# A change to a kernel

A Trainium2 kernel in raw Bass. Each change is traced through the code before it is run; then its result is given, and at the end why.

## The inputs

From the reference program:

~~~python
kernel_name = 'mk_audio_tower_d1_tok_audfeat256_r4_011a84'
~~~

The reference program's inputs, by name, type and shape:

~~~text
x: float32 [8, 375, 64]
L0_tok_l_in_w: float32 [192, 64]
L0_tok_l_in_b: float32 [192]
L0_tok_l_out_w: float32 [64, 64]
L0_tok_l_out_b: float32 [64]
L0_tok_ln1_g: float32 [64]
L0_tok_ln1_b: float32 [64]
L0_tok_ff_w1: float32 [256, 64]
L0_tok_ff_b1: float32 [256]
L0_tok_ff_w2: float32 [64, 256]
L0_tok_ff_b2: float32 [64]
L0_tok_ln2_g: float32 [64]
L0_tok_ln2_b: float32 [64]
L0_tok_m_in_w: float32 [192, 64]
L0_tok_m_in_b: float32 [192]
L0_tok_m_out_w: float32 [64, 64]
L0_tok_m_out_b: float32 [64]
L0_attn_W_Q: float32 [64, 64]
L0_attn_W_K: float32 [64, 64]
L0_attn_W_V: float32 [64, 64]
L0_ffn_Wq_pk: float32 [64, 512]
L0_ffn_pk_keys: float32 [2, 64, 8, 32]
L0_ffn_Wq: float32 [64, 512]
L0_ffn_keys_table: float32 [32768, 64]
L0_ffn_values_table: float32 [32768, 64]
L0_ffn_Wo: float32 [512, 64]
~~~

## The kernel

This version passes the check below. Parts that the changes do not touch are left out, as marked.

~~~python
from contextlib import ExitStack
import concourse.bass as bass
from concourse import mybir
import numpy as np
ALU = mybir.AluOpType
ACT = mybir.ActivationFunctionType
AX = mybir.AxisListType
F32 = mybir.dt.float32
F32R = mybir.dt.float32r
F16 = mybir.dt.float16
BF16 = mybir.dt.bfloat16
B, L, D = 8, 375, 64
NPAIR = B // 2
KSIZE = 32
LOUT = L - KSIZE + 1
NF = L // 2 + 1
S = NF + 1
XCH = 3
XROWS = L // XCH
H = 8
DH = D // H
QT = ((0, 95), (95, 94))
EPS = 1e-5
TT = ((0, 128), (128, 128), (256, 88))
NT = len(TT)
# ... lines 26 to 36 left out
for _n, _w in (("dft", XCH * 2 * NF), ("pe", S), ("eye", 128), ("mean", 128), ("batch_head", 2 * H), ("rot", 128),
               ("cos", LOUT), ("sin", LOUT), ("decay", LOUT), ("causal", 128), ("sel", 2 * 8 * 128)):
# ... lines 39 to 48 left out
BIAS = {n: i for i, n in enumerate(("bq1", "bk1", "bv1", "bo1", "g1", "b1", "fb1a", "fb1b", "fb2", "g2", "b2",
                                    "bq2", "bk2", "bv2", "bo2"))}
NBIAS = len(BIAS)
def audio_tower(nc, consts, xrows, xcols, weights, biases, pkw, wq, wo, tables, out):
    with ExitStack() as ctx:
        def sb(name, shape, dt=F32):
            return ctx.enter_context(nc.sbuf_tensor(name, shape, dt))
        ps = ctx.enter_context(nc.psum_tensor("ps", [128, 8, 512], F32))
        hT = sb("hT", [128, NPAIR, LOUT])
        cst = sb("cst", [128, NCONST])
        x2T = sb("x2T", [128, NPAIR, LOUT])
        def const(name):
            return cst[:, CONST[name][0]:CONST[name][1]]
        def weight(name):
            return wts[:, WT[name][0]:WT[name][1]]
        def bias(name):
            return bia[:, BIAS[name]:BIAS[name] + 1]
        wts, bia, epst = sb("wts", [128, NWT]), sb("bia", [128, NBIAS]), sb("epst", [128, 1])
# ... lines 67 to 73 stand in the diff
                pkw, wf, sel, eyeb, causb):
    with ExitStack() as ctx:
        def sb(name, shape, dt=F32):
            return ctx.enter_context(nc.sbuf_tensor(name, shape, dt))
        def sem(name):
            return ctx.enter_context(nc.semaphore(name))
        pkw_sb = sb("pkw_sb", [DKEY, 2, H, 128])
        s_load, wf_zeroed, wf_mm, wf_ready, cast_done = sem("s_load"), sem("wf_zeroed"), sem("wf_mm"), sem("wf_ready"), sem("cast_done")
# ... lines 82 to 86 left out
        qT = sb("qT", [128, NPAIR, S])
        kT = sb("kT", [128, NPAIR, S])
        vt = sb("vt", [95, 2, NPAIR * 128])
        qz = sb("qz", [128, 2, H, S])
# ... lines 91 to 93 left out
        heads = sb("heads", [128, H])
# ... lines 95 to 110 left out
        om = sb("om", [128, NPAIR, 2 * H])
# ... lines 112 to 116 left out
        s_const, s_dft, s_sel, s_x, s_xT, s_w = sem("s_const"), sem("s_dft"), sem("s_sel"), sem("s_x"), sem("s_xT"), sem("s_w")
        dft_done, sq_done, power_done, amp_done = sem("dft_done"), sem("sq_done"), sem("power_done"), sem("amp_done")
        last_done, src_done = sem("last_done"), sem("src_done")
        qk_mm, v_mm, q_ready, k_ready, v_ready = sem("qk_mm"), sem("v_mm"), sem("q_ready"), sem("k_ready"), sem("v_ready")
        qz_ready, score_done, max_done, bo_mm = sem("qz_ready"), sem("score_done"), sem("max_done"), sem("bo_mm")
        oz_ready = sem("oz_ready")
        heads_step = sem("heads_step")
        exp_done, ptr_done, pt0_ready, pt1_ready = sem("exp_done"), sem("ptr_done"), sem("pt0_ready"), sem("pt1_ready")
        rz_ready, bo_ready, pv_done, oT_ready = sem("rz_ready"), sem("bo_ready"), sem("pv_done"), sem("oT_ready")
        proj_mm, res_done = sem("proj_mm"), sem("res_done")
        mean_mm, cen_done, sqr_done, var_mm, rstd_done, norm_done, ln_done = (
            sem("mean_mm"), sem("cen_done"), sem("sqr_done"), sem("var_mm"), sem("rstd_done"), sem("norm_done"), sem("ln_done"))
        ff1_mm, relu_done, ff2_mm = sem("ff1_mm"), sem("relu_done"), sem("ff2_mm")
        kv2_mm, q2_mm, kv2_ready, q2_ready, q2z_ready = sem("kv2_mm"), sem("q2_mm"), sem("kv2_ready"), sem("q2_ready"), sem("q2z_ready")
        s2_mm, soft2, p2_mm, p2T_ready, o2_mm, om_done, o2_ready, tau_mm = (
            sem("s2_mm"), sem("soft2"), sem("p2_mm"), sem("p2T_ready"), sem("o2_mm"), sem("om_done"), sem("o2_ready"), sem("tau_mm"))
        plus_done, tau_step, win_step, tsum_step, mix_done = sem("plus_done"), sem("tau_step"), sem("win_step"), sem("tsum_step"), sem("mix_done")
        zero_done, vz_zeroed, vz_ready, log_done = sem("zero_done"), sem("vz_zeroed"), sem("vz_ready"), sem("log_done")
        AHEAD = {pt0_ready: 1, pt1_ready: 1, pv_done: 1, oz_ready: 1, oT_ready: 2}
        two = [slice(0, 2), slice(2, 4)]
        def bank2(b, width=S):
            return ps[:, b, 0:2 * width].rearrange("p (a s) -> p a s", a=2)
        with nc.Block() as block:
# ... lines 140 to 155 left out
            def _(pool):
# ... lines 157 to 162 left out
                for par in range(2):
                    for kt in range(2):
                        for hf in range(2):
                            c0 = 32 - 32 * hf
                            nc.gpsimd.memset(head_blocks(95, par, kt, hf)[:, :, :, c0:c0 + DH], 1.0).then_inc(vz_zeroed, 1)
                def feed_values(p):
                    for kt, (k0, kn) in enumerate(QT):
                        v = vt[0:kn, kt, 128 * p:128 * p + 128]
                        for hf in range(2):
                            c0 = 32 * hf
                            nc.gpsimd.tensor_copy(head_blocks(kn, p % 2, kt, hf)[:, :, :, c0:c0 + DH],
# ... lines 174 to 189 left out
                        feed_values(p + 1)
                    for qt in range(2):
                        divide_by_sums(p, qt)
                pool.wait_ge(oT_ready, 2 * NPAIR + 2)
                pool.wait_ge(s_sel, 16)
# ... lines 195 to 201 stand in the diff
                    for g in range(2):
                        pe.wait_ge(ready, n_ready + g)
                        nc.tensor.matmul(ps[:, g, 0:2 * S], const("mean"), x[:, two[g], :], start=True, stop=True).then_inc(mean_mm, 1)
                    for g in range(2):
                        pe.wait_ge(sqr_done, 2 * k + g + 1)
                        nc.tensor.matmul(ps[:, 2 + g, 0:2 * S], const("mean"), sqr[:, two[g], :], start=True, stop=True).then_inc(var_mm, 1)
# ... lines 208 to 210 left out
                for p in range(NPAIR):
                    for c in range(XCH):
                        mm = nc.tensor.matmul(ps[:, p, 0:2 * NF], xr[:, c, 128 * p:128 * p + 128],
                                              const("dft")[0:XROWS, 2 * NF * c:2 * NF * (c + 1)],
# ... lines 215 to 222 left out
                for kt, (k0, kn) in enumerate(QT):
# ... lines 224 to 239 left out
                def keep_busy(bank, count):
                    for _ in range(count):
                        nc.tensor.matmul(ps[:, bank, 0:2 * S], weight("q1"), src[:, two[0], :], start=True, stop=True)
                def turn_probabilities(k):
# ... lines 244 to 247 left out
                    for kt, (k0, kn) in enumerate(QT):
                        for g in range(4):
                            mm = nc.tensor.transpose(ps[0:kn, 4 + kt, 95 * g:95 * g + n],
                                                     P[0:n, t % 2, g, k0:k0 + kn], const("eye")[0:n, 0:n])
                    mm.then_inc(ptr_done, 1)
                def values(k):
# ... lines 254 to 258 left out
                    for kt, (k0, kn) in enumerate(QT):
# ... lines 260 to 287 left out
                for g in range(2):
# ... lines 289 to 293 left out
                    nc.tensor.matmul(ps[:, g, 0:2 * S], const("mean"), x1[:, two[g], :], start=True, stop=True).then_inc(mean_mm, 1)
                    if g == 0:
                        keep_busy(5, 3)
                for g in range(2):
                    pe.wait_ge(sqr_done, g + 1)
                    nc.tensor.matmul(ps[:, 2 + g, 0:2 * S], const("mean"), sqr[:, two[g], :], start=True, stop=True).then_inc(var_mm, 1)
                keep_busy(6, 4)
                for g in range(2):
                    for hf in range(2):
                        for b2 in range(2):
                            if b2 == 0 and hf == 0:
                                pe.wait_ge(ln_done, g + 1)
                            bank = (4 * b2 + 2 * hf + g + 4) % 8
# ... lines 307 to 352 left out
            def _(act):
# ... lines 354 to 370 left out
                for g in range(2):
                    act.wait_ge(qk_mm, g + 1)
                    nc.scalar.activation(qT[:, two[g], :], bank2(4 + g), ACT.Identity, bias=bias("bq1")).then_inc(q_ready, 1)
                act.wait_ge(v_mm, 2)
                nc.scalar.activation(vt[0:95, :, :], ps[0:95, 0:2, :], ACT.Copy).then_inc(v_ready, 1)
# ... lines 376 to 386 left out
                def copy_turned(k):
                    act.wait_ge(ptr_done, k + 1)
                    nc.scalar.activation(PT[:, k % 2, 1, :], ps[0:95, 5, 0:380], ACT.Copy).then_inc(pt1_ready, 1)
# ... lines 390 to 421 left out
                for kt in range(2):
                    nc.scalar.activation(vt[0:QT[kt][1], kt, :], ps[0:QT[kt][1], kt, :], ACT.Copy).then_inc(kv2_ready, 1)
# ... lines 424 to 431 left out
                for k in range(2):
                    act.wait_ge(wf_mm, k + 1)
                    fused = ps[0:64, k, :].rearrange("p (h x) -> p h x", h=H)
                    nc.scalar.activation(wf[0:64, 0, 0:H, k, :], fused, ACT.Copy).then_inc(wf_ready, 1)
                    nc.scalar.activation(wf[64:128, 1, 0:H, k, :], fused, ACT.Copy).then_inc(wf_ready, 1)
            @block.vector
            def _(dve):
# ... lines 439 to 451 left out
                V.memset(wf[64:128, 0, :, :, :], 0.0).then_inc(wf_zeroed, 1)
                V.memset(wf[0:64, 0, H, :, :], 0.0).then_inc(wf_zeroed, 1)
                V.memset(wf[0:64, 1, :, :, :], 0.0).then_inc(wf_zeroed, 1)
                V.memset(wf[64:128, 1, H, :, :], 0.0).then_inc(wf_zeroed, 1)
# ... lines 456 to 461 left out
                V.tensor_tensor(src[:, :, :], src[:, :, :], const("pe")[:, None, :].to_broadcast([128, NPAIR, S]), ALU.add).then_inc(src_done, 1)
# ... lines 463 to 483 left out
                V.tensor_tensor(heads[:, :], const("batch_head")[:, 0:H], const("batch_head")[:, H:2 * H], ALU.add).then_inc(heads_step, 1)
# ... lines 485 to 521 left out
                V.tensor_tensor(q2z[:, :, 0:2 * H], q2[:, :, None].to_broadcast([128, NPAIR, 2 * H]),
                                const("batch_head")[:, None, :].to_broadcast([128, NPAIR, 2 * H]), ALU.mult).then_inc(q2z_ready, 1)
# ... lines 524 to 535 left out
                V.tensor_tensor(om[:, :, :], ps[:, 5, 0:2 * H * NPAIR].rearrange("p (a h) -> p a h", a=NPAIR),
                                const("batch_head")[:, None, :].to_broadcast([128, NPAIR, 2 * H]), ALU.mult).then_inc(om_done, 1)
# ... lines 538 to 576 left out
def retention_and_keys(nc, ps, hT, x2T, epst, cst, const, weight, wf, sel, eyeb, causb, wq, wo, tables, out):
    with ExitStack() as ctx:
        def sb(name, shape, dt=F32):
            return ctx.enter_context(nc.sbuf_tensor("k_" + name, shape, dt))
        def sem(name):
            return ctx.enter_context(nc.semaphore("k_" + name))
# ... lines 583 to 591 left out
        LEAD = 5
        MID0, MID1 = 6, 7
        tab = sb("tab", [128, 2, NCH, 128])
        tab_high = sb("tab_high", [128, 2, 2 * NSPLIT, 128], F32R)
        tab_low = sb("tab_low", [128, 2, 2 * NSPLIT, 128], F32R)
# ... lines 597 to 603 stand in the diff
        cand = sb("cand", [128, NT, NCAND])
        rc = sb("rc", [128, NT, NCAND])
        fin = sb("fin", [128, NT, TOPK])
        small = sb("small", [128, 5, NT])
        MX, AM, FLOOR, DT, EDT = range(5)
        off = sb("off", [128, NT])
        ecs = sb("ecs", [128, NT, NCAND])
        zs = sb("zs", [128, NT])
        gain = sb("gain", [128, 2, NT])
        aS = sb("aS", [128, NT, 5, 32])
        spl = sb("spl", [128, NT, 5, 2, 32], F16)
# ... lines 615 to 620 left out
        kv = sb("kv", [128, LOUT])
        vw = sb("vw", [128, NT, D])
        qT = sb("qT", [128, 2, LOUT])
        qs = sb("qs", [64, LOUT])
        P = cst[:, CONST["cos"][0]:CONST["decay"][1]].rearrange("p (t s) -> p t s", t=NT)
        nmax = sb("nmax", [128, NT])
        zz = sb("zz", [128, NT])
        rz = sb("rz", [128, NT])
        PT = cst[:, CONST["sel"][0]:CONST["sel"][0] + NT * LOUT].rearrange("p (t s) -> p t s", t=NT)
# ... lines 630 to 635 left out
        rv = y[:, :, :, :].rearrange("p b t d -> p (b t d)").rearrange("p (t n) -> p t n", t=NT)
# ... lines 637 to 639 left out
        s_tab, tab_high_ready, tab_low_ready = [sem("s_tab0"), sem("s_tab1")], sem("tab_high_ready"), sem("tab_low_ready")
        high_done, low_done = sem("high_done"), sem("low_done")
        s_wo, s_out, passed = sem("s_wo"), sem("s_out"), sem("passed")
        zeroed, bank_zeroed, y_mm0, y_ready0 = sem("zeroed"), sem("bank_zeroed"), sem("y_mm0"), sem("y_ready0")
        mean_mm, cen_done, sqr_done, var_mm, log_done, rlog_done, ln_done = (
            sem("r_mean_mm"), sem("r_cen"), sem("r_sqr"), sem("r_var_mm"), sem("r_log"), sem("r_rstd"), sem("r_ln"))
        raw_mm, raw_ready, rot_mm, cos_done, sin_done, rot_ready = (
            sem("r_raw_mm"), sem("r_raw_ready"), sem("r_rot_mm"), sem("r_cos"), sem("r_sin"), sem("r_rot"))
        v_mm, v_ready, score_mm, dec_ready, ret_mm, ret_done = (
            sem("r_v_mm"), sem("r_v_ready"), sem("r_score_mm"), sem("r_dec"), sem("r_ret_mm"), sem("r_ret"))
        xs_ready, sim_mm, sim_ready, top_step, cand_step, mx_ready, floor_step, thr_step, rel_ready, ecs_ready, z_step, z_done, rz_z, gain_ready = (
            sem("xs_ready"), sem("sim_mm"), sem("sim_ready"), sem("top_step"), sem("cand_step"), sem("mx_ready"), sem("floor_step"), sem("thr_step"), sem("rel_ready"),
            sem("ecs_ready"), sem("z_step"), sem("z_done"), sem("rz_z"), sem("gain_ready"))
        a_ready, clamped, low_step, high_ready, x_even, x_odd = (
            sem("a_ready"), sem("clamped"), sem("low_step"), sem("high_ready"), sem("x_even"), sem("x_odd"))
        log_mm, e_done, w_done, main_done = sem("log_mm"), sem("e_done"), sem("w_done"), sem("main_done")
        q_second, qs_ready = sem("q_second"), sem("qs_ready")
        gains_mm, gains_ready, kv_ready, vw_mm, vw_ready, q_mm, qT_ready = (
            sem("gains_mm"), sem("gains_ready"), sem("kv_ready"), sem("vw_mm"), sem("vw_ready"), sem("q_mm"), sem("qT_ready"))
        s_mm, nmax_done, p_done, rz_ready, pn_ready, pt_mm, pt_ready, pt1_ready = (
            sem("s_mm"), sem("nmax_done"), sem("p_done"), sem("prz_ready"), sem("pn_ready"), sem("ppt_mm"),
            sem("ppt_ready"), sem("pt1_ready"))
        y_mm, y_done = sem("y_mm"), sem("y_done")
        AHEAD = {q_mm: 1, gain_ready: 1, main_done: 8, y_done: 1}
        def ahead(s):
            return AHEAD[s]
        def wait_alone(eng, s, value):
            eng.wait_ge(s, value)
            eng.sem_inc(passed, 1)
        def split_at(d):
            return SPLITS.index(d)
# ... lines 671 to 673 left out
        def part_of(t, slot, pair, half):
            if isinstance(pair, int):
                at = (2 * pair + half) * NPART
                return t[:, slot, at:at + NPART, :]
            return t[:, slot, bass.ds(pair * (2 * NPART) + half * NPART, NPART), :]
        def rows_of(slot, pair, half):
            first = FIRST_ROW[half]
            if isinstance(pair, int):
                return tab[:, slot, 8 * pair + first:8 * pair + first + NPART, :]
# ... lines 683 to 688 stand in the diff
            with eng.Fori(0, H // 2) as hh:
                for slot in range(2):
                    body.head(hh, slot)
                    with eng.Fori(0, NPAIR) as pair:
                        for par in range(2):
                            g = hh * 8 + pair + 4 * slot
                            i = hh * 16 + pair * 2 + (8 * slot + par)
                            body.item(i, slot, par, g, pair)
        with nc.Block() as block:
            @block.sync
            def _(sync):
                def load(slot, head):
                    if isinstance(head, int):
                        t, q = tables[head], wq[:, head, :]
                    else:
                        t = tables[bass.ds(head, 1)].rearrange("a p c d -> p (a c) d")
                        q = wq[:, bass.ds(head, 1), :].rearrange("p a d -> p (a d)")
                    sync.dma_start(tab[:, slot, :, :], t).then_inc(s_tab[slot], 16)
                    sync.dma_start(wqh[0:64, slot, 64:128], q).then_inc(s_tab[slot], 16)
                    sync.dma_start(wqh[64:128, slot, 0:64], q).then_inc(s_tab[slot], 16)
                for s, n in AHEAD.items():
                    sync.sem_inc(s, n)
# ... lines 711 to 717 stand in the diff
                    wait_alone(sync, low_step, n + 1)
                    for odd, done in ((0, x_even), (1, x_odd)):
                        for t, (t0, m) in enumerate(TT):
                            rows = -(-m // 16) * 16
                            sync.dma_start_transpose(X[:, par, odd::2, t0:t0 + rows],
# ... lines 723 to 725 left out
                class Body:
                    @staticmethod
                    def head(hh, slot):
                        wait_alone(sync, main_done, hh * (16 * NDC) + (8 * NDC * slot + ahead(main_done)))
                        wait_alone(sync, q_mm, hh * 8 + (4 * slot + ahead(q_mm)))
                        load(1 - slot, (hh * 2 + (slot + 1)) % H)
                    @staticmethod
# ... lines 733 to 746 stand in the diff
            @block.tensor
            def _(pe):
                mm_, tr_ = nc.tensor.matmul, nc.tensor.transpose
                eye = const("eye")
                for p in range(NPAIR):
                    nc.tensor.matmul(ps[:, p, 0:LOUT], const("mean"), hT[:, p, :], start=True, stop=True).then_inc(mean_mm, 1)
                for p in range(NPAIR):
                    pe.wait_ge(sqr_done, p + 1)
                    nc.tensor.matmul(ps[:, 4 + p, 0:LOUT], const("mean"), sqr[:, p, :], start=True, stop=True).then_inc(var_mm, 1)
                def second_mean(p):
# ... lines 757 to 759 left out
                    nc.tensor.matmul(ps[:, 4, 0:LOUT], const("mean"), hT[:, p, :], start=True, stop=True).then_inc(mean_mm, 1)
                def second_variance(p):
                    pe.wait_ge(sqr_done, NPAIR + p + 1)
                    if p == 1:
                        pe.wait_ge(sim_ready, 1)
                    if p > 1:
                        pe.wait_ge(log_done, NPAIR + p)
                    nc.tensor.matmul(ps[:, 5, 0:LOUT], const("mean"), sqr[:, p, :], start=True, stop=True).then_inc(var_mm, 1)
                for w in range(2):
                    for p in range(NPAIR):
# ... lines 770 to 772 left out
                        nc.tensor.matmul(ps[:, 4 * w + p, 0:LOUT], weight(("rq", "rk")[w]), x2T[:, p, :],
                                         start=True, stop=True).then_inc(raw_mm, 1)
                for w in range(2):
                    for p in range(NPAIR):
                        pe.wait_ge(raw_ready, NPAIR * w + p + 1)
                        nc.tensor.matmul(ps[:, 4 * w + p, 0:LOUT], const("rot"), raw[:, w, p, :],
                                         start=True, stop=True).then_inc(rot_mm, 1)
                for t, (t0, n) in enumerate(TT):
                    pe.wait_ge(sin_done, t + 1)
                    for p in range(NPAIR):
                        mm = nc.tensor.matmul(ps[0:n, t, 128 * p:128 * p + 128], x2T[:, p, t0:t0 + n], weight("rv"),
                                              start=True, stop=True)
                    mm.then_inc(v_mm, 1)
                def retention_scores(p):
                    pe.wait_ge(rot_ready, NPAIR + p + 1)
                    if p == 0:
                        pe.wait_ge(v_ready, NT)
                        pe.wait_ge(sin_done, 2 * NPAIR)
                    for t, (t0, n) in enumerate(TT):
                        if p > 0 and t < 2:
                            pe.wait_ge(dec_ready, 2 * NT * (p - 1) + (2, 6)[t])
                        for b2 in range(2):
                            rows = slice(64 * b2, 64 * b2 + 64)
                            mm = nc.tensor.matmul(ps[0:n, 2 * b2 + SBANK[t], SCOL[t]:SCOL[t] + LOUT - t0], rqk[rows, 1, p, t0:t0 + n],
                                                  rqk[rows, 0, p, t0:LOUT], start=True, stop=True)
                            if t != 1:
                                mm.then_inc(score_mm, 1)
                def mix(p):
                    if p >= 2:
                        pe.wait_ge(ret_done, p - 1)
                    for t, (t0, n) in enumerate(TT):
                        pe.wait_ge(dec_ready, 2 * NT * p + 2 * t + 2)
                        for b2 in range(2):
                            mm = nc.tensor.matmul(ps[64 * b2:64 * b2 + 64, 6 + p % 2, t0:LOUT],
                                                  rv[0:n, t, 128 * p + 64 * b2:128 * p + 64 * b2 + 64],
                                                  dec[p % 2][0:n, b2, DCOL[t]:DCOL[t] + LOUT - t0], start=(t == 0), stop=(t == NT - 1))
                    mm.then_inc(ret_mm, 1)
                retention_scores(0)
                retention_scores(1)
                mix(0)
                retention_scores(2)
                second_mean(0)
                mix(1)
# ... lines 816 to 829 stand in the diff
                        c = 2 * d + k
                        mm = mm_(ps[:, 2 * (d % 2) + k, 0:LOUT], sel[:, (c // 8) % 2, c % 8, :], X[:, par, c // 8, 0:LOUT], start=True, stop=True)
                    mm.then_inc(log_mm, 1)
                def table_sum(i, slot, par, d):
                    sums = ps[:, 4 + par, 0:LOUT]
                    if d not in SPLITS:
                        at = 8 * WINDOW[d // 4] + 2 * (d % 4)
                        pe.wait_ge(w_done, i * NDC + (d + 1))
                        for k in range(2):
                            mm = mm_(sums, tab[:, slot, at + k, :], W[:, d % RING, k, :], start=(d == 0 and k == 0),
                                     stop=(d == NDC - 1 and k == 1))
                    else:
# ... lines 842 to 844 left out
                        for k in range(2):
                            for t in (tab_high, tab_low):
                                mm_(sums, t[:, slot, at + k, :], W_high[:, q % SPLIT_RING, k, :],
                                    start=(d == 0 and k == 0 and t is tab_high), stop=False)
                        pe.wait_ge(low_done, i * NSPLIT + (q + 1))
                        for k in range(2):
                            mm = mm_(sums, tab_high[:, slot, at + k, :], W_low[:, q % SPLIT_RING, k, :], start=False,
                                     stop=(d == NDC - 1 and k == 1))
                    mm.then_inc(main_done, 1)
                def spread_gains(i, pj):
                    pe.wait_ge(y_done, i + ahead(y_done))
                    pe.wait_ge(gain_ready, i + ahead(gain_ready))
                    for t, (t0, m) in enumerate(TT):
                        mm = tr_(ps[:, MID1, t0:t0 + m], gain[0:m, pj, t:t + 1].to_broadcast([m, 128]), eye[0:m, 0:m])
                    mm.then_inc(gains_mm, 1)
                def queries(i, slot, pair, pj):
# ... lines 861 to 873 stand in the diff
                        if not isinstance(pairs, int):
# ... lines 875 to 889 stand in the diff
                            if t >= kt:
                                mm = tr_(ps[0:kn, bank, c0 + t0 - k0:c0 + t0 - k0 + m], P[0:m, t, k0:k0 + kn], eye[0:m, 0:m])
                    mm.then_inc(pt_mm, 1)
                def attention_output(i):
                    pe.wait_ge(pt_ready, i + 1)
                    pe.wait_ge(pt1_ready, i + 1)
                    for t, (t0, m) in enumerate(TT):
                        for kt, (k0, kn) in enumerate(TT[:t + 1]):
                            mm = mm_(ps[0:m, MID1, 64 * t:64 * t + 64], PT[0:kn, kt, t0 - k0:t0 - k0 + m], vw[0:kn, kt, :],
                                     start=(kt == 0), stop=(kt == t))
                    mm.then_inc(y_mm, 1)
                pe.wait_ge(ln_done, NPAIR + 1)
# ... lines 902 to 912 stand in the diff
                for t, (t0, m) in enumerate(TT):
                    for p in range(NPAIR):
                        mm = tr_(ps[0:m, t, 128 * p:128 * p + 128], hT[:, p, t0:t0 + m], eye)
                    mm.then_inc(y_mm0, 1)
# ... lines 917 to 924 left out
                pe.wait_ge(y_ready0, NT)
# ... lines 926 to 934 left out
                class Body:
                    @staticmethod
                    def head(hh, slot):
# ... lines 938 to 940 left out
                    def item(i, slot, par, g, pair):
                        nj = 1 - par
                        for d in range(NDC):
# ... lines 944 to 946 left out
                            else:
# ... lines 948 to 951 left out
                                log_weights(i + 1, nj, d + LEAD - NDC)
                            table_sum(i, slot, par, d)
                            if d == 1:
                                spread_gains(i, nj)
# ... lines 956 to 966 stand in the diff
                                attention_output(i)
# ... lines 968 to 975 stand in the diff
            def _(act):
                A = nc.scalar.activation
                def squares(k, p):
                    act.wait_ge(cen_done, NPAIR * k + p + 1)
                    A(sqr[:, p, :], cen[:, p, :], ACT.Square).then_inc(sqr_done, 1)
                def logarithm(k, p):
                    act.wait_ge(var_mm, NPAIR * k + p + 1)
                    A(rstd[:, p, :], ps[:, 5 if k else 4 + p, 0:LOUT], ACT.Ln, bias=epst[:, :]).then_inc(log_done, 1)
                def deviation(k, p):
                    act.wait_ge(log_done, NPAIR * k + p + 1)
                    A(rstd[:, p, :], rstd[:, p, :], ACT.Exp, scale=-0.5).then_inc(rlog_done, 1)
# ... lines 987 to 992 left out
                for w in range(2):
                    for p in range(NPAIR):
                        act.wait_ge(raw_mm, NPAIR * w + p + 1)
                        A(raw[:, w, p, :], ps[:, 4 * w + p, 0:LOUT], ACT.Copy).then_inc(raw_ready, 1)
                for t, (t0, n) in enumerate(TT):
                    act.wait_ge(v_mm, t + 1)
                    A(rv[0:n, t, :], ps[0:n, t, :], ACT.Copy).then_inc(v_ready, 1)
                def copy_similarities(n):
                    act.wait_ge(sim_mm, n + 1)
                    if not isinstance(n, int) or n > 0:
                        act.wait_ge(a_ready, n * 2)
                    A(sS[:, 0:2, :, :], ps[:, sim_bank(n), 0:256], ACT.Copy)
                    A(sS[0:88, 2, :, :], ps[0:88, sim_bank(n), 256:384], ACT.Copy).then_inc(sim_ready, 1)
                def candidate_weights(n):
                    act.wait_ge(rel_ready, n + 1)
                    A(ecs[:, :, :], ecs[:, :, :], ACT.Exp)
                    act.wait_ge(thr_step, n * 2 + 2)
                    A(small[:, EDT, :], small[:, DT, :], ACT.Exp).then_inc(ecs_ready, 1)
                def high_part(n):
                    act.wait_ge(clamped, n * 2 + 2)
                    if not isinstance(n, int):
                        act.wait_ge(x_even, n * 48)
                        act.wait_ge(x_odd, n * 48)
                    A(spl[:, :, :, 0, :], aS[:, :, :, :], ACT.Copy).then_inc(high_ready, 1)
                def exponentials(i, d):
                    act.wait_ge(main_done, i * NDC + (d - RING + 1 + ahead(main_done)))
                    act.wait_ge(log_mm, i * NDC + (d + 1))
                    A(W[:, d % RING, :, :], ps[:, 2 * (d % 2):2 * (d % 2) + 2, 0:LOUT], ACT.Exp).then_inc(e_done, 1)
                def weights_high(i, d):
                    act.wait_ge(main_done, i * NDC + (split_before(d, SPLIT_RING) + 1 + ahead(main_done)))
                    act.wait_ge(w_done, i * NDC + (d + 1))
                    A(W_high[:, split_at(d) % SPLIT_RING, :, :], W[:, d % RING, :, :], ACT.Copy).then_inc(high_done, 1)
                def table_high(slot, loads, pair, half):
                    act.wait_ge(s_tab[slot], loads * 48)
                    o, rows = part_of(tab_high, slot, pair, half), rows_of(slot, pair, half)
                    A(o, rows, ACT.Copy).then_inc(tab_high_ready, 1)
                def copy_gains(i):
                    act.wait_ge(gains_mm, i + 1)
# ... lines 1031 to 1038 stand in the diff
                def probabilities(i, pj, t):
                    act.wait_ge(nmax_done, i * 3 + 3)
                    m, (bank, c0) = TT[t][1], score_area(t, pj)
                    A(P[0:m, t, 0:TT[t][0] + m], ps[0:m, bank, c0:c0 + TT[t][0] + m], ACT.Exp, bias=nmax[0:m, t:t + 1],
                      accum_out=zz[0:m, t:t + 1]).then_inc(p_done, 1)
                def copy_turned_probabilities(i):
                    act.wait_ge(pt_mm, i + 1)
                    A(PT[:, 0, :], ps[:, MID1, 0:LOUT], ACT.Copy)
                    A(PT[0:88, 2, 0:88], ps[0:88, MID1, LOUT:LOUT + 88], ACT.Copy).then_inc(pt_ready, 1)
                for pair in range(NPAIR):
                    for half in range(2):
                        table_high(0, 1, pair, half)
# ... lines 1051 to 1064 left out
                for t, (t0, m) in enumerate(TT):
                    act.wait_ge(y_mm0, t + 1)
                    A(y[0:m, :, t, :], ps[0:m, t, :].rearrange("p (b d) -> p b d", b=B), ACT.Copy).then_inc(y_ready0, 1)
# ... lines 1068 to 1076 left out
                class Body:
                    @staticmethod
                    def head(hh, slot):
                        pass
                    @staticmethod
                    def item(i, slot, par, g, pair):
                        nj = 1 - par
                        for d in range(NDC):
# ... lines 1085 to 1093 left out
                            if d == 2:
                                copy_gains(i)
                            if d == 5:
                                candidate_weights(i + 1)
                            if d == 6:
# ... lines 1099 to 1108 stand in the diff
                                copy_turned_probabilities(i)
                            if d == 11:
                                table_high(1 - slot, i // 16 + (1 + slot), pair, par)
                rounds(act, Body)
                n = H * B
                copy_gains(n)
                copy_projected_values(n)
                for t in range(NT):
                    probabilities(n, 1, t)
                copy_turned_probabilities(n)
                act.wait_ge(y_done, n + 1 + ahead(y_done))
                for t, (t0, m) in enumerate(TT):
                    act.dma_start(out[:, t0:t0 + m, :].rearrange("b t d -> t b d"), y[0:m, :, t, :]).then_inc(s_out, 16)
                act.wait_ge(s_out, 16 * NT)
            @block.gpsimd
            def _(pool):
                G = nc.gpsimd
                G.memset(qT[:, :, :], 0.0).then_inc(zeroed, 1)
# ... lines 1127 to 1130 left out
                for w in range(2):
                    for p in range(NPAIR):
# ... lines 1133 to 1135 left out
                        nc.gpsimd.tensor_tensor(rcos[:, p, :], raw[:, w, p, :], const("cos"), ALU.mult).then_inc(cos_done, 1)
                def centre(n, a, o):
                    G.tensor_tensor(aS[:, :, a:4:2, :], sS[:, :, a, :].rearrange("p t (u j) -> p t u j", u=2),
                                    o.to_broadcast([128, NT, 2, 32]), ALU.subtract).then_inc(a_ready, 1)
# ... lines 1140 to 1144 left out
                def candidates(n):
                    pool.wait_ge(top_step, n * STEPS + 18)
                    pool.wait_ge(z_done, n)
                    for c, lo, hi, k in ((0, 0, 4, 16), (64, 4, 16, 3)):
                        G.tensor_tensor(cand[:, :, c:c + (hi - lo) * k].rearrange("p t (a b) -> p t a b", b=k),
                                        top[:, :, 1, lo:hi, None].to_broadcast([128, NT, hi - lo, k]),
                                        top[:, :, 0, None, 0:k].to_broadcast([128, NT, hi - lo, k]), ALU.add).then_inc(cand_step, 1)
# ... lines 1152 to 1155 left out
                def relative_sums(n):
                    pool.wait_ge(top_step, n * STEPS + 22)
                    G.tensor_tensor(ecs[:, :, :], cand[:, :, :], fin[:, :, 0:1].to_broadcast([128, NT, NCAND]), ALU.subtract).then_inc(rel_ready, 1)
# ... lines 1159 to 1185 left out
                def table_low(slot, head, pair, half):
                    pool.wait_ge(tab_high_ready, head * 8 + (pair * 2 + (half + 1)))
                    G.tensor_tensor(part_of(tab_low, slot, pair, half), rows_of(slot, pair, half),
                                    part_of(tab_high, slot, pair, half).bitcast(F32), ALU.subtract).then_inc(tab_low_ready, 1)
# ... lines 1190 to 1207 left out
                class Body:
                    @staticmethod
                    def head(hh, slot):
# ... lines 1211 to 1240 left out
            def _(dve):
# ... lines 1242 to 1245 left out
                V.memset(wos[64:128, :, :], 0.0).then_inc(zeroed, 1)
# ... lines 1247 to 1249 left out
                def normed(k, p):
                    dve.wait_ge(rlog_done, NPAIR * k + p + 1)
                    V.tensor_tensor(x2T[:, p, :], cen[:, p, :], rstd[:, p, :], ALU.mult).then_inc(ln_done, 1)
# ... lines 1253 to 1256 left out
                for w in range(2):
                    for p in range(NPAIR):
                        dve.wait_ge(rot_mm, NPAIR * w + p + 1)
                        dve.wait_ge(cos_done, NPAIR * w + p + 1)
                        V.tensor_tensor(raw[:, w, p, :], ps[:, 4 * w + p, 0:LOUT], const("sin"), ALU.mult).then_inc(sin_done, 1)
                        dve.wait_ge(sin_done, NPAIR * w + p + 1)
                        V.tensor_tensor(rqk[:, w, p, :], raw[:, w, p, :], rcos[:, p, :], ALU.add).then_inc(rot_ready, 1)
                def decay(p):
                    if p >= 2:
                        dve.wait_ge(ret_mm, p - 1)
                    for t, (t0, n) in enumerate(TT):
                        for b2 in range(2):
                            dve.wait_ge(score_mm, 4 * p + (b2 + 1 if t == 0 else 4))
                            V.tensor_tensor(dec[p % 2][0:n, b2, DCOL[t]:DCOL[t] + LOUT - t0],
                                            ps[0:n, 2 * b2 + SBANK[t], SCOL[t]:SCOL[t] + LOUT - t0],
                                            const("decay")[0:n, 0:LOUT - t0], ALU.mult).then_inc(dec_ready, 1)
# ... lines 1273 to 1284 left out
                def halves_max(n, second):
                    if second:
                        wait_alone(dve, top_step, n * STEPS + 12)
                    else:
                        wait_alone(dve, sim_ready, n + 1)
# ... lines 1290 to 1329 left out
                def scale_sums(i, pj):
                    dve.wait_ge(gains_ready, i + 1)
                    dve.wait_ge(main_done, i * NDC + ahead(main_done))
                    V.tensor_tensor(kv[:, :], ps[:, 4 + pj, 0:LOUT], gains[:, :], ALU.mult).then_inc(kv_ready, 1)
# ... lines 1334 to 1337 left out
                def row_max(i, pj):
                    dve.wait_ge(s_mm, i + 1)
                    for t, (t0, m) in enumerate(TT):
                        bank, c0 = score_area(t, pj)
                        V.tensor_reduce(nmax[0:m, t:t + 1], ps[0:m, bank, c0:c0 + t0 + m], AX.X, ALU.max, negate=True).then_inc(nmax_done, 1)
# ... lines 1343 to 1345 left out
                def copy_turned_probabilities(i, pj):
                    dve.wait_ge(pt_mm, i + 1)
                    V.tensor_copy(PT[:, 1, 0:216], ps[:, 4 + pj, 0:216]).then_inc(pt1_ready, 1)
                def add_output(i, b):
                    dve.wait_ge(y_mm, i + 1)
                    for t, (t0, m) in enumerate(TT):
                        o = y[0:m, b, t, :] if isinstance(b, int) else y[0:m, bass.ds(b, 1), t, :].rearrange("p a d -> p (a d)")
                        a = V.scalar_tensor_tensor(o, ps[0:m, MID1, 64 * t:64 * t + 64], rz[0:m, t:t + 1], o, ALU.mult, ALU.add)
                    a.then_inc(y_done, 1)
                dve.wait_ge(zeroed, 9)
                def chosen(n):
                    dve.wait_ge(mx_ready, n + 1)
                    for t in range(NT):
# ... lines 1359 to 1384 left out
                class Body:
                    @staticmethod
                    def head(hh, slot):
                        pass
                    @staticmethod
                    def item(i, slot, par, g, pair):
                        nj = 1 - par
                        for d in range(NDC):
                            if d == 9:
                                row_max(i, nj)
# ... lines 1395 to 1405 left out
                                threshold(i + 1)
                            if d == 4:
                                scale_sums(i, nj)
                            if d == 6:
# ... lines 1410 to 1416 stand in the diff
                                softmax_sum(i + 1)
                            if d == 11:
                                halves_drop(i + 2, 1)
                                row_sum(i)
                            if d == 12:
                                copy_turned_probabilities(i, nj)
                            if d == 13:
                                halves_max(i + 2, True)
                            if d == 14:
                                largest_score(i + 2)
                                add_output(i, pair * 2 if par else ((pair + 3) % 4) * 2 + 1)
                rounds(dve, Body)
                n = H * B
# ... lines 1430 to 1434 left out
def _constants():
# ... lines 1436 to 1452 left out
    put("batch_head", (p[:, None] // DH == np.arange(2 * H)[None, :]).astype(np.float32))
# ... lines 1454 to 1463 left out
    put("causal", np.where(p[None, :] > p[:, None], -1.0e30, 0.0).astype(np.float32))
# ... lines 1465 to 1524 left out
~~~

## The check

Each version is built for the chip and then run in the instruction-level simulator with its race detector on. The run must end, and the outputs must be finite and agree with the reference within bounds. A version can fail by a data race, a semaphore race, a deadlock, NaN or inf, wrong values, a read of memory that it has not written, or a refusal by the build. The simulator fills memory that was never written with NaN and refuses most reads of bytes that still belong to an earlier tile.

## Change 1, to the kernel above

~~~diff
--- before.py
+++ after.py
@@ -67,7 +67,7 @@
         wf = sb("wf", [128, 2, H + 1, 2, NKEY])
         sel = sb("sel", [128, 2, 8, 128], F16)
         eyeb = sb("eyeb", [128, 128], BF16)
-        causb = sb("causb", [128, 128], BF16)
+        causb = sb("causb", [128, 384], BF16)
         token_mixer(nc, ps, hT, const, weight, bias, epst, cst, wts, bia, consts, xrows, xcols, weights, biases, pkw, wf, sel, eyeb, causb)
         retention_and_keys(nc, ps, hT, x2T, epst, cst, const, weight, wf, sel, eyeb, causb, wq, wo, tables, out)
 def token_mixer(nc, ps, hT, const, weight, bias, epst, cst, wts, bia, consts, xrows, xcols, weights, biases,
@@ -195,7 +195,8 @@
                 pool.wait_ge(s_const, 16)
                 nc.gpsimd.tensor_copy(sel[:, :, :, :].rearrange("p w c m -> p (w c m)"), const("sel")).then_inc(cast_done, 1)
                 nc.gpsimd.tensor_copy(eyeb[:, :], const("eye")).then_inc(cast_done, 1)
-                nc.gpsimd.tensor_copy(causb[:, :], const("causal")).then_inc(cast_done, 1)
+                nc.gpsimd.memset(causb[:, 0:256], 0.0).then_inc(cast_done, 1)
+                nc.gpsimd.tensor_copy(causb[:, 256:384], const("causal")).then_inc(cast_done, 1)
             @block.tensor
             def _(pe):
                 def layer_norm(k, x, ready, n_ready, n):
@@ -597,7 +598,7 @@
         wqh = sb("wqh", [128, 2, 128])
         wos = sb("wos", [128, H, D])
         y = sb("y", [128, B, NT, D])
-        xs = sb("xs", [128, LOUT])
+        xs = sb("xs", [64, 2, LOUT])
         sS = sb("sS", [128, NT, 2, NKEY])
         rp = sb("rp", [128, NT, 2, NKEY])
         top = sb("top", [128, NT, 2, TOPK])
@@ -683,6 +684,8 @@
             return tab[:, slot, bass.ds(pair * 8 + first, NPART), :]
         def score_area(t, pj):
             return ((4 + pj, 0), (4 + pj, 128), (MID1, 0))[t]
+        def value_area(t):
+            return ((MID0, NT * 128), (MID0, NT * 128 + 64), (MID1, LOUT))[t]
         def sim_bank(n):
             return 5 if isinstance(n, int) and n == 0 else MID0
         def rounds(eng, body):
@@ -711,7 +714,8 @@
                 load(0, 0)
                 sync.dma_start(wos[0:64, :, :], wo).then_inc(s_wo, 16)
                 sync.wait_ge(ln_done, NPAIR + 2)
-                sync.dma_start(xs[:, :], x2T[:, 1, :]).then_inc(xs_ready, 16)
+                for par in range(2):
+                    sync.dma_start(xs[:, par, :], x2T[64 * par:64 * par + 64, 1, :]).then_inc(xs_ready, 16)
                 sync.wait_ge(zeroed, 9)
                 sync.dma_start(qT[64:128, 1, :], qs[:, :]).then_inc(q_second, 16)
                 def turn_scores(n, par):
@@ -733,14 +737,15 @@
                     def item(i, slot, par, g, pair):
                         if par == 1:
                             wait_alone(sync, sim_mm, i + 3)
-                            sync.dma_start(xs[:, :], x2T[:, bass.ds((pair + 2) % NPAIR, 1), :].rearrange("p a s -> p (a s)")).then_inc(xs_ready, 16)
+                            for b in range(2):
+                                sync.dma_start(xs[:, b, :], x2T[64 * b:64 * b + 64, bass.ds((pair + 2) % NPAIR, 1), :].rearrange("p a s -> p (a s)")).then_inc(xs_ready, 16)
                         turn_scores(i + 1, 1 - par)
                         if par == 0:
                             wait_alone(sync, s_mm, i + 1)
                             wait_alone(sync, qs_ready, g + 1)
                             sync.dma_start(qT[64:128, 1, :], qs[:, :]).then_inc(q_second, 16)
                 rounds(sync, Body)
-                sync.wait_ge(xs_ready, 16 * (H * NPAIR + 1))
+                sync.wait_ge(xs_ready, 32 * (H * NPAIR + 1))
                 sync.wait_ge(q_second, 16 * (H * NPAIR + 1))
                 sync.wait_ge(x_even, 48 * (H * B + 1))
                 sync.wait_ge(x_odd, 48 * (H * B + 1))
@@ -816,14 +821,9 @@
                 second_variance(0)
                 retention_scores(3)
                 mix(2)
-                def similarities(n, par, head, g=None):
-                    if g is not None:
-                        pe.wait_ge(sim_ready, n)
-                        wait_alone(pe, xs_ready, g * 16 + 16)
+                def first_similarities(n):
                     for t, (t0, m) in enumerate(TT):
-                        rhs = wf[:, par, head, :, :] if isinstance(head, int) else \
-                            wf[:, par, bass.ds(head, 1), :, :].rearrange("p a b k -> p (a b) k")
-                        mm = mm_(ps[0:m, sim_bank(n), 128 * t:128 * t + 128], (x2T[:, 0, :] if g is None else xs)[:, t0:t0 + m], rhs, start=True, stop=True)
+                        mm = mm_(ps[0:m, sim_bank(n), 128 * t:128 * t + 128], x2T[:, 0, t0:t0 + m], wf[:, n, 0, :, :], start=True, stop=True)
                     mm.then_inc(sim_mm, 1)
                 def log_weights(i, par, d):
                     for k in range(2):
@@ -861,13 +861,24 @@
                     wait_alone(pe, kv_ready, i + 1)
                     mm_(ps[:, 4 + pj, 0:LOUT], wqh[:, slot, :], x2T[:, bass.ds(pair, 1), :].rearrange("p a s -> p (a s)"),
                         start=True, stop=True).then_inc(q_mm, 1)
-                def project_values(i, head):
-                    wait_alone(pe, kv_ready, i + 1)
-                    rhs = wos[:, head, :] if isinstance(head, int) else wos[:, bass.ds(head, 1), :].rearrange("p a d -> p (a d)")
-                    for t, (t0, m) in enumerate(TT):
-                        mm = mm_(ps[0:m, MID1, 64 * t:64 * t + 64], kv[:, t0:t0 + m], rhs, start=True, stop=True)
-                    mm.then_inc(vw_mm, 1)
-                def attention_scores(i, pj, pairs):
+                def project_values(t, head):
+                    t0, m = TT[t]
+                    bank, c0 = value_area(t)
+                    rhs = wos[0:64, head, :] if isinstance(head, int) else wos[0:64, bass.ds(head, 1), :].rearrange("p a d -> p (a d)")
+                    return mm_(ps[0:m, bank, c0:c0 + 64], kv[0:64, t0:t0 + m], rhs, start=(bank == MID0), stop=(bank == MID0))
+                def causal_mask(t, pj):
+                    t0, m = TT[t]
+                    bank, c0 = score_area(t, pj)
+                    mm_(ps[0:m, bank, c0:c0 + t0 + m], eyeb[0:m, 0:m], causb[0:m, 256 - t0:256 + m], start=(t != 1), stop=False)
+                def key_scores(t, pj):
+                    t0, m = TT[t]
+                    bank, c0 = score_area(t, pj)
+                    return mm_(ps[0:m, bank, c0:c0 + t0 + m], qT[64:128, pj, t0:t0 + m], kv[64:128, 0:t0 + m], start=False, stop=(t > 0))
+                def similarities(t, par, head):
+                    t0, m = TT[t]
+                    return mm_(ps[0:m, MID0, 128 * t:128 * t + 128], xs[:, par, t0:t0 + m],
+                               wf[0:64, 0, bass.ds(head, 1), :, :].rearrange("p a b k -> p (a b) k"), start=True, stop=True)
+                def attention_scores(i, pj, pairs, head, following=None):
                     if pj == 0:
                         pe.wait_ge(qT_ready, pairs + 1)
                     else:
@@ -875,15 +886,25 @@
                             pe.wait_ge(qT_ready, pairs + 1)
                             pe.wait_ge(qs_ready, pairs + 1)
                         pe.wait_ge(q_second, pairs * 16 + 16)
-                    wait_alone(pe, vw_ready, i + 1)
-                    for t, (t0, m) in enumerate(TT):
-                        keys = t0 + m
-                        bank, c0 = score_area(t, pj)
-                        mm_(ps[0:m, bank, c0:c0 + keys], qT[:, pj, t0:t0 + m], kv[:, 0:keys], start=True, stop=False)
-                        mm = mm_(ps[0:m, bank, c0 + t0:c0 + keys], eyeb[0:m, 0:m], causb[0:m, 0:m], start=False, stop=True)
-                    mm.then_inc(s_mm, 1)
+                    if following is not None:
+                        pe.wait_ge(sim_ready, i + 2)
+                        wait_alone(pe, xs_ready, pairs * 32 + 32)
+                    wait_alone(pe, kv_ready, i + 1)
+                    for t in range(NT):
+                        causal_mask(t, pj)
+                    key_scores(0, pj)
+                    project_values(2, head)
+                    key_scores(1, pj)
+                    project_values(0, head)
+                    project_values(1, head).then_inc(vw_mm, 1)
+                    key_scores(2, pj).then_inc(s_mm, 1)
+                    if following is not None:
+                        for t in range(NT):
+                            mm = similarities(t, *following)
+                        mm.then_inc(sim_mm, 1)
                 def turn_probabilities(i, pj):
                     pe.wait_ge(p_done, i * 3 + 3)
+                    pe.wait_ge(vw_ready, i + 1)
                     for kt, (k0, kn) in enumerate(TT):
                         bank, c0 = ((MID1, 0), (4 + pj, 0), (MID1, LOUT))[kt]
                         for t, (t0, m) in enumerate(TT):
@@ -902,11 +923,11 @@
                 def keep_busy(count):
                     for _ in range(count):
                         mm_(ps[:, 3, 0:LOUT], const("mean"), x2T[:, 0, :], start=True, stop=True)
-                similarities(0, 0, 0)
+                first_similarities(0)
                 mix(3)
                 pe.wait_ge(zeroed, 9)
                 pe.wait_ge(ret_done, 3)
-                similarities(1, 1, 0)
+                first_similarities(1)
                 keep_busy(3)
                 second_mean(1)
                 pe.wait_ge(ret_done, NPAIR)
@@ -956,11 +977,8 @@
                             if d == 5:
                                 if par == 0:
                                     queries(i, slot, pair, nj)
-                                project_values(i, g // 4 if par else ((g + 31) // 4) % 8)
-                            if d == 6:
-                                similarities(i + 2, par, (g + 1) // 4, g)
                             if d == 7:
-                                attention_scores(i, nj, g)
+                                attention_scores(i, nj, g, g // 4 if par else ((g + 31) // 4) % 8, (par, (g + 1) // 4))
                             if d == 11:
                                 turn_probabilities(i, nj)
                             if d == 13:
@@ -968,8 +986,7 @@
                 rounds(pe, Body)
                 n = H * B
                 spread_gains(n, 1)
-                project_values(n, H - 1)
-                attention_scores(n, 1, H * NPAIR)
+                attention_scores(n, 1, H * NPAIR, H - 1)
                 turn_probabilities(n, 1)
                 attention_output(n)
             @block.scalar
@@ -1031,8 +1048,9 @@
                     A(gains[:, :], ps[:, MID1, 0:LOUT], ACT.Copy).then_inc(gains_ready, 1)
                 def copy_projected_values(i):
                     act.wait_ge(vw_mm, i + 1)
-                    A(vw[:, 0:2, :], ps[:, MID1, 0:128], ACT.Copy)
-                    A(vw[0:88, 2, :], ps[0:88, MID1, 128:192], ACT.Copy).then_inc(vw_ready, 1)
+                    act.wait_ge(nmax_done, i * 3 + 3)
+                    A(vw[:, 0:2, :], ps[:, MID0, NT * 128:NT * 128 + 128], ACT.Copy)
+                    A(vw[0:88, 2, :], ps[0:88, MID1, LOUT:LOUT + 64], ACT.Copy).then_inc(vw_ready, 1)
                 def copy_queries(g):
                     act.wait_ge(q_mm, g + (1 + ahead(q_mm)))
                     A(qT[64:128, 0, :], ps[64:128, 5, 0:LOUT], ACT.Copy, scale=D ** -0.5).then_inc(qT_ready, 1)
@@ -1099,10 +1117,10 @@
                                 high_part(i + 1)
                                 if par == 0:
                                     copy_queries(g)
-                                copy_projected_values(i)
-                            if d == 7:
+                            if d == 8:
                                 copy_similarities(i + 2)
                             if d == 9:
+                                copy_projected_values(i)
                                 for t in range(NT):
                                     probabilities(i, nj, t)
                             if d == 12:
@@ -1410,7 +1428,7 @@
                                 if par == 0:
                                     copy_second_queries(g)
                                 chosen(i + 1)
-                            if d == 8:
+                            if d == 9:
                                 halves_max(i + 2, False)
                             if d == 10:
                                 halves_drop(i + 2, 0)
~~~

### Trace

1. Hunks in order.
 - `causb` grows to [128, 384] BF16.
 - Pool zeroes `causb[:, 0:256]` and casts the mask into 256:384, so `cast_done` gets four increments.
 - `xs` becomes [64, 2, LOUT].
 - `value_area` adds MID0 columns 384 and 448 and MID1 column 344.
 - Sync loads `xs` by two DMAs; the final `xs_ready` wait becomes 32*(H*NPAIR+1).
 - PE: `first_similarities` replaces the unrolled calls. `attention_scores` now holds masks, key scores, values and similarities at d == 7. `turn_probabilities` gains a wait on `vw_ready`. The tail follows suit.
 - ACT: `copy_projected_values` reads MID0 and MID1, also waits on `nmax_done`, and moves to d == 9; `copy_similarities` moves to d == 8.
 - DVE: `halves_max(i + 2, False)` moves to d == 9.

2. Mask contents. `causb[0:m, 256 - t0:256 + m]` gives columns 256:384 for t=0 (128 wide), 128:384 for t=1 (256 wide) and 0:344 for t=2. The first t0 columns are zero and the rest is the causal block, and each width equals t0+m. With `eyeb[0:m, 0:m]` stationary, the output is the mask itself. Both operands are BF16, and 344 columns fit one bank. Every column of `causb` is written by the memset or the copy.

3. Is `causb` complete before use? Writer and reader stand in two different functions, each with its own `nc.Block()`. No printed line waits on `cast_done`; a wait in the omitted lines cannot be judged. The new increment is on the same Pool queue as the others, and no printed count depends on three. This stays a residual doubt, not a finding.

4. Accumulation bits in bank 4+pj. `causal_mask(0)` has start=True over 128 partitions. The Trainium skill's PSUM page says such a matmul clears the bits of the whole 2 KiB bank in the quadrants it writes. `causal_mask(1)` with start=False into 128:384 then finds clear bits and overwrites. `key_scores(0)` (0:128) and `key_scores(1)` (128:384) come later with start=False and add. `stop` is False on the first and True on the last; by the same page the last-flag has no effect on hardware. The result is mask plus scores, as wanted.

5. Bits in MID1. `causal_mask(2)` has start=True on 88 rows, so quadrants 0 to 2 are cleared and columns 0:344 set. `project_values(2)` writes 344:408 on the same 88 rows with start=False (`bank == MID0` is false): clear bits, so it overwrites. `key_scores(2)` then adds into 0:344. The ranges are disjoint and no second start falls between them. In MID0 each value and similarity matmul has start=True, but none of them accumulates, and clearing bits leaves data intact.

6. Operand halves. `project_values` now contracts `kv[0:64]` with `wos[0:64]`; the dropped half met `V.memset(wos[64:128, :, :], 0.0)`. `key_scores` contracts rows 64:128 of `qT` and `kv`; the dropped half met `G.memset(qT[:, :, :], 0.0)`, since all printed writes of `qT` go to 64:128. Both matmul operands start at the same partition, 0 or 64.

7. Similarities. Formerly par=1 used `wf[:, 1, ...]`, zero in rows 0:64 and equal to `fused` in 64:128. The same `fused` is copied to `wf[0:64, 0, 0:H, k, :]`. Now `xs[:, 1, :]` holds x rows 64:128 at partitions 0:64, so `wf[0:64, 0, head]` is the right partner. At g=31, head=(31+1)//4=8=H, which `V.memset(wf[0:64, 0, H, :, :], 0.0)` fills. `first_similarities(0)` and `(1)` reproduce the old calls with `wf[:, n, 0, :, :]`.

8. `xs_ready` counts. Two initial DMAs give 32; g=0 waits `pairs * 32 + 32` = 32. Item 1 (par=1, g=0) waits `sim_mm` >= 4, which is two first sets plus items 0 and 1, then issues two more DMAs, giving 64 for g=1. At g=31 PE waits 1024; the final DMAs bring 1056 = 32*33, sync's last wait. Two DMAs do share the semaphore, but only their full sum is awaited, and the next two start only after PE has consumed it. Both halves of `xs` have been read by then.

9. Different row tiles. The skill's PSUM page warns of two TensorE writes from different row tiles into one bank at once. The order is key 0 (bank 4+pj), value 2 (MID1), key 1 (4+pj), values 0 and 1 (MID0), key 2 (MID1), similarities (MID0). Neighbours from different halves always hit different banks. The only same-bank pair across halves is value 2 and key 2. Matmuls start in program order; value 0 uses the same rows as value 2, so it streams after it, and value 1 after value 0, and key 2 starts no earlier than value 1. The masks use 128 or 88 rows, overlapping both halves, so they precede the key and value matmuls in the array.

10. MID0 between engines. Could ACT read values at 384:512 while PE writes similarities into the same bank? `nmax_done` alone does not prevent this, because similarities follow `s_mm`. But ACT runs `copy_similarities(i + 2)` at d == 8 first, and that waits `sim_mm` >= i+3, the last similarity. ACT's queue is in order, so the value read comes after. The next PE writes to MID0 come in item i+1, after PE's wait `vw_ready` >= i+1 in `turn_probabilities(i)`. In the tail there are no similarities, and the earlier copies precede `vw_ready` of item 255.

11. MID1 and bank 4+pj. `causal_mask(2)` overwrites the spread gains; `kv_ready` follows `gains_ready`, so ACT has read them. For pj=1 the query in bank 5 is guarded by `qT_ready` and `qs_ready`; for pj=0, bank 4's sums are guarded by `kv_ready`. ACT's read of value 2 in MID1 waits `nmax_done` >= 3i+3, so DVE's `row_max` and PE's `key_scores(2)` are over. The transposes that overwrite column 344 wait `vw_ready`, which closes that write-after-read.

12. Reuse of `vw` and `kv`. `copy_projected_values(i + 1)` waits `vw_mm` >= i+2, after `attention_output(i)` in PE order. `scale_sums(i + 1)` follows `row_max(i)`, which waited `s_mm`, after all reads of `kv`.

13. Cycles? PE d=7 needs `sim_ready` i+2 (previous item, or two prologue copies for i=0), `xs_ready` and `kv_ready` (DVE d=4). ACT d=8 needs PE d=7, the same one-step distance as the former 7 on 6. DVE d=9 runs `row_max` before `halves_max`; neither feeds ACT d=8. ACT d=9 needs `nmax_done`, which `probabilities` already needed. PE d=11 needs `vw_ready` from ACT d=9. Sync's xs reload in odd items now waits for PE d=7 rather than d=6; the turned `X` is first needed at d=11, since d+LEAD must reach NDC=16. No circle appears.

14. Tail and space. The tail calls `attention_scores(n, 1, H * NPAIR, H - 1)` with no similarities; ACT waits `vw_mm` 257 and `nmax_done` 771. DVE's tail lines are left out. SBUF grows by 512 + 1376 bytes per partition; the total cannot be formed.

15. Weighing. No certain fault was found. The riskiest new access is ACT's read of MID0 columns 384:512 beside the similarities, closed by `act.wait_ge(sim_mm, n + 1)` run earlier on the same queue. What remains is the unseen use of `cast_done`, a possible race in the row-tile interleaving, and space. The forecast is that the check is passed.

Verdict before the run: it passes the check (chance of passing: 82 in 100).

### Result

The version failed with a data race.

~~~text
PsumBankConflict: PSUM bank conflict (core 0): PE WRITE(ps) and the earlier PE WRITE(ps) both use PSUM bank 7, partitions 0-31, and nothing orders them: the earlier instruction is PE instruction #951 and engine PE is only synchronized with PE instructions through #936. PSUM collision: two Tensor Engine matmuls from different row tiles (stationary operands at SBUF partitions 0 and 64, tiling mode 64x128) write the same PSUM bank quadrant (partitions 0-87 and 0-87) without ordering. The PE array runs different row tiles of one tiling mode concurrently; on trn2 this is NRT error 1004 (PSUM_COLLISION) at 4 or more fp32 columns per matmul and silently wrong sums at 1-2 columns.
Prior Instruction I-2433 :  PE Matmult out=[dt.float32@ps_set+3928:[[4096, 88], [1, 64]]] in=[dt.float32@k_wos_set:R[PE_tmp_2431][[512, 64], [1, 64]], dt.float32@k_kv_set+256:[[344, 64], [1, 88]]] start_tensor_calc=False stop_tensor_calc=False tile_size=(64, 128) tile_position=(0, 0) 
Current Instruction I-2437 :  PE Matmult out=[dt.float32@ps_set+3584:[[4096, 88], [1, 344]]] in=[dt.float32@k_kv_set+22016:[[344, 64], [1, 344]], dt.float32@k_qT_set+44632:[[688, 64], [1, 88]]] start_tensor_calc=False stop_tensor_calc=True tile_size=(64, 128) tile_position=(64, 0)  update:S[k_s_mm]++1
~~~

## Trying a fix

The prior instruction is `project_values(2, head)`: offset 3928 = 7*512 + 344, 88 rows, `kv` and `wos` partitions 0:64. The current one is `key_scores(2, pj)`: offset 3584 = 7*512, 344 columns, `kv` and `qT` partitions 64:128. Change 1 placed these two row tiles in MID1. Step 9 names the pair but takes program order as enough; row tiles run concurrently, and the intervening key 1 and values 0 and 1 supply no wait. The columns differ, but the bank and quadrants do not. The repair can order value 2 before key 2. `project_values(1, head)` already increments `vw_mm` after value 2 in PE order, so waiting there keeps the layout and needs no semaphore. The other printed pairs across halves use different banks.

~~~diff
--- before.py
+++ after.py
@@ -898,4 +898,5 @@
                     project_values(0, head)
                     project_values(1, head).then_inc(vw_mm, 1)
+                    pe.wait_ge(vw_mm, i + 1)
                     key_scores(2, pj).then_inc(s_mm, 1)
                     if following is not None:
~~~

`vw_mm` rises once per item, so i + 1 is reached only when value 1, and with it value 2, has completed; key 2 then has bank 7 to itself. The awaited increment stands earlier on the same queue, so no deadlock arises, and the tail count 257 also fits. No space or increment is added. The remaining risk is a later fault hidden by this early stop, or the detector not crediting value 2 through value 1. Chance of passing: 87 in 100.

The patched version passed the check.

The run confirms that waiting on `vw_mm` orders the pair for the checker; the patched version was not run on a chip. The patch cures the fault, giving up any overlap of key 2 with values 0 and 1. "The tail count 257" is false: `n = H * B` is 64, so the wait is for 65. "The other printed pairs" holds inside `attention_scores`; in `retention_scores` it rests on `SBANK`, which is left out.

## Why change 1 failed

The deciding rule is in the message and on the Trainium skill's PSUM page: different row tiles may not access one bank at the same time, and software must synchronize them. In the earlier kernel both contractions took all 128 rows (`kv[:, t0:t0 + m]`, `qT[:, pj, ...]`), and the wait on `vw_ready` stood between them. Whether these two overlap on a chip, with three matmuls between them, was not run.

The trace in hindsight. Step 9 went wrong. It found the right pair, "The only same-bank pair across halves is value 2 and key 2", and then closed it by inferred timing: "value 0 uses the same rows as value 2, so it streams after it". Even if granted, that orders starts of streaming. It does not show that value 2's last PSUM write lands before key 2 writes.

The skill's tensor page says that one matmul's drain overlaps the next one's fill, and that matmuls on different row groups run concurrently. Between `key_scores(0, pj)` and `key_scores(2, pj).then_inc(s_mm, 1)` the failing version has no wait, so the pair should have stayed open as the leading fault. The patched version puts one there.

Step 15 kept "a possible race in the row-tile interleaving" but still forecast a pass. Step 13 also used "NDC=16", a value not printed. Steps 10 and 14 took a wrong item count: with `H * B` = 64 the last looped item is 63, not 255, and the tail waits are for 65 and 195, not 257 and 771.

To carry over. When a change splits a full-height contraction into row tiles, such as halves at partitions 0 and 64, list every pair of matmuls from different row tiles that share a PSUM bank and quadrant, disjoint columns included. If the two are in one tiling mode, require between them a semaphore wait that is reached only when the earlier matmul has completed, or an explicit drain; matmuls issued in between are neither.
